# A change to a kernel

A Trainium2 kernel in raw Bass. Each change is traced through the code before it is run; then its result is given, and at the end why.

## The inputs

From the reference program:

~~~python
kernel_name = 'mk_gnn_resnorm_d4_gnn_r64_39b743'
~~~

The reference program's inputs, by name, type and shape:

~~~text
x: float32 [50000, 128]
src: int32 [25000]
dst: int32 [25000]
edge_weight: float32 [25000]
edge_weight1: float32 [25000, 1]
L0_gnn_W_edge: float32 [257, 128]
L0_gnn_b_edge: float32 [128]
L0_gnn_W_node: float32 [256, 128]
L0_gnn_b_node: float32 [128]
L1_gnn_q_w0: float32 [128, 128]
L1_gnn_q_b0: float32 [128]
L1_gnn_k_w0: float32 [128, 128]
L1_gnn_k_b0: float32 [128]
L1_gnn_v_w0: float32 [128, 128]
L1_gnn_v_b0: float32 [128]
L1_gnn_s_w0: float32 [128, 128]
L1_gnn_s_b0: float32 [128]
L1_gnn_q_w1: float32 [128, 128]
L1_gnn_q_b1: float32 [128]
L1_gnn_k_w1: float32 [128, 128]
L1_gnn_k_b1: float32 [128]
L1_gnn_v_w1: float32 [128, 128]
L1_gnn_v_b1: float32 [128]
L1_gnn_s_w1: float32 [128, 128]
L1_gnn_s_b1: float32 [128]
L2_gnn_W_l: float32 [128, 128]
L2_gnn_b_l: float32 [128]
L2_gnn_W_r: float32 [128, 128]
L2_gnn_b_r: float32 [128]
L2_gnn_W_e: float32 [1, 128]
L2_gnn_att: float32 [4, 32]
L2_gnn_bias: float32 [128]
L2_gnn_ln_w: float32 [128]
L2_gnn_ln_b: float32 [128]
L3_gnn_W: float32 [128, 128]
~~~

## The kernel

This version passes the check below. Parts that the changes do not touch are left out, as marked.

~~~python
from contextlib import ExitStack
import concourse.bass as bass
from concourse import mybir
from concourse.alu_op_type import AluOpType as ALU
F32 = mybir.dt.float32
BF16 = mybir.dt.bfloat16
I32 = mybir.dt.int32
U8 = mybir.dt.uint8
ACT = mybir.ActivationFunctionType
AX_X = mybir.AxisListType.X
P = 128
NODES, EDGES = 50000, 25000
TILE = 512
STEPS = 50
EDGE_ROWS = STEPS * TILE
# ... lines 16 to 18 left out
FAR = float(2 ** 100)
# ... lines 20 to 27 left out
        self.slot = c % 2
        self.half = i + (c - c % 2) // 2
# ... lines 30 to 48 left out
def wait(eng, sem, value):
    if not (isinstance(value, int) and value <= 0):
        eng.wait_ge(sem, value)
# ... lines 52 to 70 left out
def setup(nc, io, h):
    with ExitStack() as ctx:
# ... lines 73 to 96 left out
        def _(sp):
            def load(dst, src):
                sp.dma_start(dst, src).then_inc(loaded, 16)
# ... lines 100 to 123 left out
            sp.dma_start(io["far"], h.far[0:1, :]).then_inc(far_stored, 16)
            sp.wait_ge(far_stored, 16)
        @block.vector
        def _(dve):
# ... lines 128 to 149 left out
            link(nc.vector.tensor_tensor(h.w_lr[:, :], h.w["w_l"][:, :], h.w["w_r"][:, :], ALU.add))
# ... lines 151 to 162 left out
            def masks(t):
                now = t.tile(0)
                dve.wait_ge(dst_landed[now.slot], 16 * (now.half + 1))
# ... lines 166 to 177 left out
        def _(pool):
# ... lines 179 to 184 left out
            def scatter(t):
                now = t.tile(0)
                wait(pool, scattered[now.slot], 64 * now.half)
# ... lines 188 to 219 left out
def free_of_stores(eng, t, g, a, b, node_stored, edge_stored):
    if a == 0:
        wait(eng, node_stored[g.slot], 16 * g.half)
    if b == 3:
        e = Tile(g.i, g.c - 1)
        wait(eng, edge_stored[e.slot], 16 * e.half)
# ... lines 226 to 238 left out
def layer0(nc, io, h):
    with ExitStack() as ctx:
# ... lines 241 to 243 left out
        bank = lambda name: ctx.enter_context(nc.psum_tensor(name, [P, TILE], F32))
# ... lines 245 to 248 left out
        xsT, xdT = sb("xsT", [P, 2, TILE]), sb("xdT", [P, 2, TILE])
# ... lines 250 to 256 left out
        psT = [bank(f"psT{k}") for k in range(2)]
        psZ = bank("psZ")
        psY = [bank(f"psY{k}") for k in range(2)]
        psE = [bank(f"psE{k}") for k in range(2)]
# ... lines 261 to 263 left out
        (starts, ix_ready, found_kept, turned, turned_sb, erow_zero, z_ready, z01_ready, msg_ready, red_ready,
         yn_ready, ye_ready, yn01_ready, ye01_ready, lrn_ready, lre_ready, tn_ready, te_ready,
         en_ready, ee_ready, cn_ready, ce_ready, sq_ready, var_ready, lnv_ready, rstd_ready, out_ready) = map(sem, (
# ... lines 267 to 272 left out
        def _(pool):
            def step(t):
                now, last = t.tile(0), t.tile(1)
                if now:
                    s = now.slot
                    wait(pool, found_landed[s], 128 * now.half)
                    wait(pool, src_landed[s], 64 * now.half)
                    wait(pool, dst_landed[s], 64 * now.half)
# ... lines 281 to 294 left out
                if last:
                    pool.wait_ge(found_landed[last.slot], 128 * (last.half + 1))
# ... lines 297 to 315 left out
        def _(pe):
            def turn(k, now, rows, landed, count):
                pe.wait_ge(landed, count)
                wait(pe, turned_sb, 4 * now.n + k - 1)
# ... lines 320 to 322 left out
            def centred(dst, src):
                for o, x in zip(quarters(dst), quarters(src)):
                    ins = nc.tensor.matmul(o, x, h.w["center"][:, :], start=True, stop=True)
                return ins
            def step(t):
# ... lines 328 to 340 left out
                if now:
                    pe.wait_ge(turned_sb, 4 * now.n + 2)
                    pe.wait_ge(erow_landed[s], 16 * (now.half + 1))
# ... lines 344 to 348 left out
                    for b in range(2):
                        pe.wait_ge(turned_sb, 4 * now.n + 3 + b)
# ... lines 351 to 356 left out
                if last:
                    pe.wait_ge(te_ready, last.n + 1)
                    wait(pe, cn_ready, 2 * last.n + 1)
                    centred(psE[0], tT[:, 2, :]).then_inc(ee_ready, 1)
                if now:
                    for b in range(2):
# ... lines 363 to 367 left out
                        centred(psE[b], tT[:, b, :]).then_inc(en_ready, 1)
            run_steps(pe, 1, step)
        @block.scalar
        def _(act):
            nc.scalar.preload_act_table_set(LN_EXP)
            def step(t):
                now, last, (g, a, b) = t.tile(0), t.tile(1), t.group(1)
                if now:
                    s = now.slot
                    for k, dst in enumerate((xsT[:, s, :], xdT[:, s, :], xnT[:, s, 0, :], xnT[:, s, 1, :])):
# ... lines 378 to 384 left out
                        nc.scalar.activation(dst, psT[k % 2][:, :], ACT.Copy).then_inc(turned_sb, 1)
# ... lines 386 to 405 left out
                if last:
                    act.wait_ge(ee_ready, last.n + 1)
                    nc.scalar.activation(cen[:, g.slot, 2, :], psE[0][:, :], ACT.Copy).then_inc(ce_ready, 1)
                if now:
                    for k in range(2):
                        act.wait_ge(en_ready, 2 * now.n + 1 + k)
                        nc.scalar.activation(cen[:, g.slot, k, :], psE[k][:, :], ACT.Copy).then_inc(cn_ready, 1)
# ... lines 413 to 421 left out
        def _(dve):
            nc.vector.memset(erow[:, :, :], 0.0).then_inc(erow_zero, 1)
            def step(t):
# ... lines 425 to 438 left out
                if last:
                    dve.wait_ge(lre_ready, last.n + 1)
                    wait(dve, ee_ready, last.n)
                    nc.vector.tensor_tensor(tT[:, 2, :], lr[:, 2, :], xdT[:, last.slot, :],
                                            ALU.add).then_inc(te_ready, 1)
                if now:
# ... lines 445 to 455 left out
                    for k in range(2):
                        dve.wait_ge(lrn_ready, 2 * now.n + 1 + k)
                        wait(dve, en_ready, 2 * now.n - 1 + k)
# ... lines 459 to 462 left out
def gather_pair(nc, pool, h, now, table, ix, ix_ready, starts, xs, xd, src_landed, dst_landed, turned, per_step):
    s = now.slot
    wait(pool, src_landed[s], 64 * now.half)
    wait(pool, dst_landed[s], 64 * now.half)
# ... lines 467 to 475 left out
def conv(nc, io, h, layer):
    with ExitStack() as ctx:
# ... lines 478 to 481 left out
        bank = lambda name: ctx.enter_context(nc.psum_tensor(tag + name, [P, TILE], F32))
# ... lines 483 to 490 left out
        xsT, xdT = sb("xsT", [P, 2, TILE]), sb("xdT", [P, 2, TILE])
# ... lines 492 to 501 left out
        psT = [bank(f"psT{k}") for k in range(2)]
        psQ, psV, psA = bank("psQ"), bank("psV"), bank("psA")
        psE = [bank(f"psE{k}") for k in range(3)]
# ... lines 505 to 507 left out
        (starts, ix_ready, turned, turned_sb, q_ready, q_sb, k_ready, v_ready, kq_ready, a_ready, carry_ready, m_ready,
         drop_ready, dropm_ready, c_ready, u_ready, p_ready, pv_ready, den_ready, num_ready, lnd_ready, rden_ready,
         agg_ready, en_ready, ee_ready, pre_ready, pren_ready, pree_ready, sq_ready, var_ready, lnv_ready, rstd_ready,
         out_ready) = map(sem, (
             "starts", "ix_ready", "turned", "turned_sb", "q_ready", "q_sb", "k_ready", "v_ready", "kq_ready", "a_ready",
             "carry_ready", "m_ready", "drop_ready", "dropm_ready", "c_ready", "u_ready", "p_ready", "pv_ready",
             "den_ready", "num_ready", "lnd_ready", "rden_ready", "agg_ready", "en_ready", "ee_ready", "pre_ready",
# ... lines 515 to 543 left out
        def _(pe):
            def turn(k, now, rows, landed, count):
                pe.wait_ge(landed, count)
                wait(pe, turned_sb, 4 * now.n + k - 1)
                for o, x in zip(quarters(psT[k % 2]), quarters(rows)):
                    ins = nc.tensor.transpose(o, x, h.w["ident"][:, :])
                ins.then_inc(turned, 1)
            def step(t):
                now, last = t.tile(0), t.tile(1)
                if now:
                    s = now.slot
                    turn(0, now, xs[:, s, :], src_landed[s], 64 * (now.half + 1))
                    turn(1, now, xd[:, s, :], dst_landed[s], 64 * (now.half + 1))
                    turn(2, now, xn[:, s, 0, :], node_landed[s], 16 * (now.half + 1))
                    turn(3, now, xn[:, s, 1, :], node_landed[s], 16 * (now.half + 1))
                    pe.wait_ge(turned_sb, 4 * now.n + 2)
                    wait(pe, kq_ready, now.n)
                    nc.tensor.matmul(psQ[:, :], w_q[:, :], xdT[:, s, :], start=True, stop=True).then_inc(q_ready, 1)
                    for k in range(2):
                        pe.wait_ge(turned_sb, 4 * now.n + 3 + k)
                        wait(pe, pren_ready, 2 * now.n - 1 + k)
                        for o, x in zip(quarters(psE[k]), quarters(xnT[:, s, k, :])):
                            ins = nc.tensor.matmul(o, x, w_s[:, :], start=True, stop=True)
                        ins.then_inc(en_ready, 1)
                    pe.wait_ge(q_sb, now.n + 1)
                    nc.tensor.matmul(psQ[:, :], w_k[:, :], xsT[:, s, :], start=True, stop=True).then_inc(k_ready, 1)
                    wait(pe, pv_ready, now.n)
                    nc.tensor.matmul(psV[:, :], w_v[:, :], xsT[:, s, :], start=True, stop=True).then_inc(v_ready, 1)
                if last:
                    pe.wait_ge(agg_ready, last.n + 1)
                    wait(pe, pree_ready, last.n)
                    for o, x, y in zip(quarters(psE[2]), quarters(agg), quarters(xdT[:, last.slot, :])):
                        nc.tensor.matmul(o, x, to_rows[:, :], start=True, stop=False)
                        ins = nc.tensor.matmul(o, y, w_s[:, :], start=False, stop=True)
                    ins.then_inc(ee_ready, 1)
                if now:
                    pe.wait_ge(kq_ready, now.n + 1)
                    wait(pe, u_ready, now.n)
                    nc.tensor.matmul(psA[:, :], h.w["heads8"][:, :], kq[:, :], start=True, stop=True).then_inc(a_ready, 1)
            run_steps(pe, 1, step)
        @block.scalar
        def _(act):
            nc.scalar.preload_act_table_set(LN_EXP)
            def step(t):
                now, last, (g, a, b) = t.tile(0), t.tile(1), t.group(1)
                if now:
                    s = now.slot
                    for k, dst in enumerate((xsT[:, s, :], xdT[:, s, :])):
                        act.wait_ge(turned, 4 * now.n + k + 1)
                        if k == 0:
                            wait(act, v_ready, now.n - 1)
                        else:
                            wait(act, ee_ready, now.n - 1)
                        nc.scalar.activation(dst, psT[k][:, :], ACT.Copy).then_inc(turned_sb, 1)
                if last:
# ... lines 599 to 601 left out
                    act.wait_ge(u_ready, last.n + 1)
                    wait(act, pv_ready, last.n)
                    wait(act, den_ready, last.n)
                    nc.scalar.activation(p[:, :], u[:, :], ACT.Exp).then_inc(p_ready, 1)
                if now:
                    for k in range(2):
                        act.wait_ge(turned, 4 * now.n + k + 3)
                        wait(act, en_ready, 2 * now.n - 3 + k)
                        nc.scalar.activation(xnT[:, s, k, :], psT[k][:, :], ACT.Copy).then_inc(turned_sb, 1)
                    act.wait_ge(q_ready, now.n + 1)
                    wait(act, kq_ready, now.n)
                    nc.scalar.activation(q[:, :], psQ[:, :], ACT.Identity, bias=b_q).then_inc(q_sb, 1)
# ... lines 614 to 627 left out
                elif g:
# ... lines 629 to 636 left out
        def _(dve):
            nc.vector.memset(m[:, 0, 0:1], 0.0).then_inc(carry_ready, 1)
            def step(t):
                now, last, (g, a, b) = t.tile(0), t.tile(1), t.group(1)
                if last:
                    s = last.slot
                    dve.wait_ge(a_ready, last.n + 1)
                    dve.wait_ge(carry_ready, last.n + 1)
                    here = bass.ds(last.n * TILE, TILE)
                    nc.vector.tensor_tensor_scan(m[:, s, 1:TILE + 1], h.far[:, here], psA[:, :], m[:, s, 0:1],
# ... lines 647 to 649 left out
                    nc.vector.tensor_tensor(drop[:, :], m[:, s, 0:TILE], m[:, s, 1:TILE + 1],
                                            ALU.subtract).then_inc(drop_ready, 1)
                    wait(dve, p_ready, last.n)
                    nc.vector.tensor_tensor(u[:, :], psA[:, :], m[:, s, 1:TILE + 1], ALU.subtract).then_inc(u_ready, 1)
                    dve.wait_ge(drop_ready, last.n + 1)
                    wait(dve, c_ready, last.n)
                    nc.vector.scalar_tensor_tensor(out=dropm[:, :], in0=drop[:, :], scalar=0.0, in1=h.far[:, here],
# ... lines 657 to 661 left out
                    nc.vector.scalar_tensor_tensor(out=pv[:, :], in0=psV[:, :], scalar=b_v, in1=p[:, :],
                                                   op0=ALU.add, op1=ALU.mult).then_inc(pv_ready, 1)
# ... lines 664 to 670 left out
                    dve.wait_ge(pv_ready, last.n + 1)
# ... lines 672 to 678 left out
                if now:
                    dve.wait_ge(k_ready, now.n + 1)
                    dve.wait_ge(q_sb, now.n + 1)
                    wait(dve, a_ready, now.n)
                    nc.vector.scalar_tensor_tensor(out=kq[:, :], in0=psQ[:, :], scalar=b_k, in1=q[:, :],
                                                   op0=ALU.add, op1=ALU.mult).then_inc(kq_ready, 1)
                if last:
                    dve.wait_ge(rden_ready, last.n + 1)
                    dve.wait_ge(num_ready, last.n + 1)
                    wait(dve, ee_ready, last.n)
# ... lines 689 to 692 left out
                if g and layer:
                    wait(dve, out_ready, g.n - 1)
                    for k in range(a, b):
                        if k < 2:
                            dve.wait_ge(en_ready, 2 * now.n + 1 + k)
                            dve.wait_ge(x1n_landed[now.slot], 16 * (now.half + 1))
                        else:
                            dve.wait_ge(ee_ready, last.n + 1)
                            dve.wait_ge(x1e_landed[last.slot], 16 * (last.half + 1))
                        nc.vector.tensor_tensor(pre[:, g.slot, k, :], psE[k][:, :], x1r[:, g.slot, k, :],
# ... lines 703 to 710 left out
                elif g:
                    wait(dve, out_ready, g.n - 1)
                    for k in range(a, b):
                        if k < 2:
                            dve.wait_ge(en_ready, 2 * now.n + 1 + k)
                        else:
                            dve.wait_ge(ee_ready, last.n + 1)
                        nc.vector.tensor_tensor(by_row(pre[:, g.slot, k, :]), by_row(psE[k][:, :]),
# ... lines 719 to 721 left out
def layer2(nc, io, h):
    with ExitStack() as ctx:
# ... lines 724 to 726 left out
        bank = lambda name: ctx.enter_context(nc.psum_tensor("g_" + name, [P, TILE], F32))
# ... lines 728 to 730 left out
        xsT, xdT = sb("xsT", [P, 2, TILE]), sb("xdT", [P, 2, TILE])
        xn, xnT = sb("xn", [P, 2, 2, TILE]), sb("xnT", [P, 2, 2, TILE])
        erow = sb("erow", [P, 2, TILE])
        far = sb("far", [P, 2, TILE], BF16)
        z02, zs02, zl, zsl, lself, top = (sb(n, [P, TILE]) for n in ("z02", "zs02", "zl", "zsl", "lself", "top"))
        m = sb("m", [P, 2, TILE + 1])
        drop, dropm, c, u, us, p, ps = (sb(n, [P, TILE]) for n in ("drop", "dropm", "c", "u", "us", "p", "ps"))
        both, pv, pvs = (sb(n, [P, TILE]) for n in ("both", "pv", "pvs"))
        den, num = sb("den", [P, 2, TILE]), sb("num", [P, 2, TILE])
        rden, agg = sb("rden", [P, TILE]), sb("agg", [P, TILE])
        gT, x2r = sb("gT", [P, 3, TILE]), sb("x2r", [P, 2, 3, TILE])
        pre1, n1, affT, pre2 = (sb(n, [P, 3, TILE]) for n in ("pre1", "n1", "affT", "pre2"))
        x3o, x4o = sb("x3o", [P, 2, 3, TILE]), sb("x4o", [P, 2, 2, TILE])
        sq1, sq2, sq3 = sb("sq1", [P, 3, TILE]), sb("sq2", [P, 3, TILE]), sb("sq3", [P, 2, TILE])
# ... lines 745 to 750 stand in the diff
             "node_stored", "edge_stored", "out_stored")]
        (starts, starts_sp, ix_ready, turned, turned_sb, erow_zero, z_ready, zs_ready, z02_ready, zs02_ready, zl_ready, zsl_ready,
         y_ready, v_ready, s_ready, a_ready, as_ready, lself_ready, top_ready, carry_ready, m_ready, drop_ready,
         dropm_ready, u_ready, us_ready, c_ready, p_ready, ps_ready, both_ready, pv_ready, pvs_ready, ptot_ready,
         den_ready, num_ready, lnd_ready, rden_ready, agg_ready, gn_ready, ge_ready, en_ready, ee_ready, pre1n_ready,
         pre1e_ready, n1_ready, n1n_turned, n1e_turned, affn_ready, affe_ready, fn_ready, fe_ready, pre2n_ready,
         pre2e_ready, x3_ready, x4_ready) = map(sem, (
             "starts", "starts_sp", "ix_ready", "turned", "turned_sb", "erow_zero", "z_ready", "zs_ready", "z02_ready",
             "zs02_ready", "zl_ready", "zsl_ready", "y_ready", "v_ready", "s_ready", "a_ready", "as_ready",
             "lself_ready", "top_ready", "carry_ready", "m_ready", "drop_ready", "dropm_ready", "u_ready", "us_ready",
             "c_ready", "p_ready", "ps_ready", "both_ready", "pv_ready", "pvs_ready", "ptot_ready", "den_ready",
             "num_ready", "lnd_ready", "rden_ready", "agg_ready", "gn_ready", "ge_ready", "en_ready", "ee_ready",
             "pre1n_ready", "pre1e_ready", "n1_ready", "n1n_turned", "n1e_turned", "affn_ready", "affe_ready",
             "fn_ready", "fe_ready", "pre2n_ready", "pre2e_ready", "x3_ready", "x4_ready"))
# ... lines 765 to 772 left out
        def _(sp):
            sp.wait_ge(erow_zero, 1)
            def step(t):
                now, last, (g0, _, _), (g2, a2, b2), (g3, a3, b3) = (
                    t.tile(0), t.tile(1), t.group(0), t.group(3), t.group(4))
                if now:
# ... lines 779 to 786 left out
                    sp.dma_start(far[:, s, :], io["far"][:, bass.ds(now.n * TILE, TILE)].to_broadcast([P, TILE])
                                 ).then_inc(far_landed[s], 16)
                if g0:
                    wait(sp, pre2n_ready, 2 * g0.n - 2)
                    sp.sem_inc(starts_sp, 1)
                    wait(sp, pre2e_ready, g0.n - 2)
                    sp.sem_inc(starts_sp, 1)
                    if now:
                        sp.dma_start(x2r[:, g0.slot, 0:2, :], node_rows(table, now.n)).then_inc(x2n_landed[now.slot], 16)
                    if last:
                        sp.dma_start(by_row(x2r[:, g0.slot, 2, :]),
# ... lines 798 to 807 left out
        def _(pe):
            def turned_rows(dst, src):
                for o, x in zip(quarters(dst), quarters(src)):
                    ins = nc.tensor.transpose(o, x, h.w["ident"][:, :])
                return ins
            def centred(dst, src):
                for o, x in zip(quarters(dst), quarters(src)):
                    ins = nc.tensor.matmul(o, x, h.w["center"][:, :], start=True, stop=True)
                return ins
            def step(t):
                now, last, (g, a, b) = t.tile(0), t.tile(1), t.group(1)
                before, _, before_b = t.group(2)
                if now:
                    s = now.slot
                    for k, (rows, landed, count) in enumerate((
                            (xs[:, s, :], src_landed[s], 64), (xd[:, s, :], dst_landed[s], 64),
                            (xn[:, s, 0, :], node_landed[s], 16), (xn[:, s, 1, :], node_landed[s], 16))):
# ... lines 825 to 840 stand in the diff
                                     start=False, stop=True).then_inc(z_ready, 1)
                    wait(pe, gn_ready, 2 * now.n)
                    nc.tensor.matmul(psY[:, :], h.w_lr[:, :], xdT[:, s, :], start=True, stop=True).then_inc(zs_ready, 1)
                    wait(pe, pv_ready, now.n)
# ... lines 845 to 857 stand in the diff
                    for k in range(a, b):
                        if k == 2:
                            if a == 0:
                                pe.wait_ge(affn_ready, 2 * g.n + 1)
                            turned_rows(psT[0], n1[:, 2, :]).then_inc(n1e_turned, 1)
                        else:
# ... lines 864 to 900 stand in the diff
            nc.scalar.preload_act_table_set(LN_EXP)
            def step(t):
                now, last = t.tile(0), t.tile(1)
                (g0, a0, b0), (g1, a1, b1), (g2, a2, b2), (g3, a3, b3) = (t.group(k) for k in range(4))
                if now:
                    s = now.slot
                    for k, dst in enumerate((xsT[:, s, :], xdT[:, s, :])):
                        act.wait_ge(turned, 4 * now.n + k + 1)
                        wait(act, v_ready if k == 0 else s_ready, now.n - 1)
                        nc.scalar.activation(dst, psT[k][:, :], ACT.Copy).then_inc(turned_sb, 1)
                    for ps_, ready, count_ready, bias, dst, read in (
                            (psZ, z_ready, z02_ready, h.x2blr, z02, zl_ready),
                            (psY, zs_ready, zs02_ready, h.x2b_self, zs02, zsl_ready)):
                        act.wait_ge(ready, now.n + 1)
                        wait(act, read, now.n)
                        nc.scalar.activation(dst[:, :], ps_[:, :], ACT.Identity, bias=bias[:, :],
                                             scale=0.2).then_inc(count_ready, 1)
                nc.scalar.preload_act_table_set(LN_EXP)
                if last:
# ... lines 920 to 922 left out
                    act.wait_ge(u_ready, last.n + 1)
                    wait(act, pv_ready, last.n)
                    wait(act, both_ready, last.n)
                    nc.scalar.activation(p[:, :], u[:, :], ACT.Exp).then_inc(p_ready, 1)
                    act.wait_ge(us_ready, last.n + 1)
                    wait(act, pvs_ready, last.n)
                    nc.scalar.activation(ps[:, :], us[:, :], ACT.Exp).then_inc(ps_ready, 1)
                if now:
                    for k in range(2):
                        act.wait_ge(turned, 4 * now.n + k + 3)
                        wait(act, y_ready, 2 * now.n - 3 + k)
                        nc.scalar.activation(xnT[:, s, k, :], psT[k][:, :], ACT.Copy).then_inc(turned_sb, 1)
                for k, (g, a, b, used) in enumerate(((g1, a1, b1, n1_ready), (g2, a2, b2, x3_ready),
                                                     (g3, a3, min(b3, 2), x4_ready))):
                    if g and a < b:
                        act.wait_ge(var_ready[k], g.n + 1)
                        wait(act, rstd_ready[k], g.n)
                        nc.scalar.activation(lnv[k][:, 4 * a:4 * b], var[k][:, 4 * a:4 * b], ACT.Ln,
                                             bias=h.eps[:, :], scale=1.0 / P).then_inc(lnv_ready[k], 1)
                        act.wait_ge(lnv_ready[k], g.n + 1)
                        wait(act, used, g.n)
                        nc.scalar.activation(rstd[k][:, 4 * a:4 * b], lnv[k][:, 4 * a:4 * b], ACT.Exp,
                                             scale=-0.5).then_inc(rstd_ready[k], 1)
                if last:
                    act.wait_ge(den_ready, last.n + 1)
                    wait(act, agg_ready, last.n)
                    nc.scalar.activation(rden[:, :], den[:, last.slot, :], ACT.Ln,
                                         bias=h.den_eps[:, :]).then_inc(lnd_ready, 1)
                    act.wait_ge(lnd_ready, last.n + 1)
                    nc.scalar.activation(rden[:, :], rden[:, :], ACT.Exp, scale=-1.0).then_inc(rden_ready, 1)
                if g1:
                    for k in range(a1, b1):
                        if k == 2:
                            act.wait_ge(n1e_turned, g1.n)
                            wait(act, fe_ready, g1.n - 1)
                        else:
                            act.wait_ge(n1n_turned, 2 * g1.n + 1 + k)
                            wait(act, fn_ready, 2 * g1.n - 1 + k)
                        nc.scalar.activation(affT[:, k, :], psT[k % 2][:, :], ACT.Identity, bias=h.col("ln_b"),
                                             scale=h.col("ln_w")).then_inc(affe_ready if k == 2 else affn_ready, 1)
                if now:
                    for k, ps_ in enumerate((psZ, psY)):
                        act.wait_ge(y_ready, 2 * now.n + 1 + k)
                        wait(act, en_ready, 2 * now.n - 1 + k)
                        nc.scalar.activation(gT[:, k, :], ps_[:, :], ACT.Gelu, bias=h.bl_out[:, :],
                                             scale=1.0 / (1.0 + DEN_EPS)).then_inc(gn_ready, 1)
                if last:
                    act.wait_ge(agg_ready, last.n + 1)
                    wait(act, ee_ready, last.n)
                    nc.scalar.activation(gT[:, 2, :], agg[:, :], ACT.Gelu, bias=h.col("g_bias")).then_inc(ge_ready, 1)
# ... lines 973 to 977 left out
                if g1:
                    if a1 == 0:
                        act.wait_ge(pre2n_ready, 2 * g1.n + 2)
                    if b1 == 3:
                        act.wait_ge(pre2e_ready, g1.n)
                    wait(act, var_ready[1], g1.n)
                    nc.scalar.activation(sq2[:, a1:b1, :], pre2[:, a1:b1, :], ACT.Square).then_inc(sq_ready[1], 1)
                if g0:
                    if now:
                        act.wait_ge(pre1n_ready, 2 * now.n + 2)
                    if last:
                        act.wait_ge(pre1e_ready, last.n + 1)
                    wait(act, var_ready[0], g0.n)
                    nc.scalar.activation(sq1[:, a0:b0, :], pre1[:, a0:b0, :], ACT.Square).then_inc(sq_ready[0], 1)
            run_steps(act, 3, step)
        @block.vector
        def _(dve):
            nc.vector.memset(erow[:, :, :], 0.0).then_inc(erow_zero, 1)
            nc.vector.memset(m[:, 0, 0:1], 0.0).then_inc(carry_ready, 1)
            def scaled(k, g, dst, src, a, b, ready, factor=1.0):
                dve.wait_ge(rstd_ready[k], g.n + 1)
                scale = rstd[k][:, 4 * a:4 * b].rearrange("p (b o) -> p b o", o=1).to_broadcast([P, 4 * (b - a), P])
                nc.vector.scalar_tensor_tensor(out=by_row(dst.rearrange("p b n -> p (b n)")),
                                               in0=by_row(src.rearrange("p b n -> p (b n)")), scalar=factor,
                                               in1=scale, op0=ALU.mult, op1=ALU.mult).then_inc(ready, 1)
            def step(t):
                now, last = t.tile(0), t.tile(1)
                (g0, a0, b0), (g1, a1, b1), (g2, a2, b2), (g3, a3, b3) = (t.group(k) for k in range(4))
                if last:
                    s = last.slot
                    dve.wait_ge(a_ready, last.n + 1)
                    dve.wait_ge(lself_ready, last.n + 1)
                    wait(dve, m_ready, last.n)
                    nc.vector.tensor_tensor(top[:, :], psA[:, :], lself[:, :], ALU.max).then_inc(top_ready, 1)
                    dve.wait_ge(top_ready, last.n + 1)
                    dve.wait_ge(carry_ready, last.n + 1)
                    nc.vector.tensor_tensor_scan(m[:, s, 1:TILE + 1], far[:, s, :], top[:, :], m[:, s, 0:1],
                                                 ALU.add, ALU.max).then_inc(m_ready, 1)
                    dve.wait_ge(m_ready, last.n + 1)
                    wait(dve, dropm_ready, last.n)
                    nc.vector.tensor_tensor(drop[:, :], m[:, s, 0:TILE], m[:, s, 1:TILE + 1],
                                            ALU.subtract).then_inc(drop_ready, 1)
                    wait(dve, p_ready, last.n)
                    nc.vector.tensor_tensor(u[:, :], psA[:, :], m[:, s, 1:TILE + 1], ALU.subtract).then_inc(u_ready, 1)
                    dve.wait_ge(drop_ready, last.n + 1)
                    wait(dve, c_ready, last.n)
                    nc.vector.scalar_tensor_tensor(out=dropm[:, :], in0=drop[:, :], scalar=0.0, in1=far[:, s, :],
                                                   op0=ALU.min, op1=ALU.add).then_inc(dropm_ready, 1)
# ... lines 1026 to 1031 stand in the diff
                        wait(dve, rstd_ready[k], g.n)
# ... lines 1033 to 1045 stand in the diff
                    nc.vector.scalar_tensor_tensor(out=pv[:, :], in0=psV[:, :], scalar=h.col("b_l"), in1=p[:, :],
                                                   op0=ALU.add, op1=ALU.mult).then_inc(pv_ready, 1)
                    dve.wait_ge(ps_ready, last.n + 1)
                    wait(dve, num_ready, last.n)
                    nc.vector.scalar_tensor_tensor(out=pvs[:, :], in0=psS[:, :], scalar=h.col("b_l"), in1=ps[:, :],
                                                   op0=ALU.add, op1=ALU.mult).then_inc(pvs_ready, 1)
                    wait(dve, den_ready, last.n)
                    nc.vector.tensor_tensor(both[:, :], p[:, :], ps[:, :], ALU.add).then_inc(both_ready, 1)
                    dve.wait_ge(pv_ready, last.n + 1)
                    dve.wait_ge(pvs_ready, last.n + 1)
# ... lines 1056 to 1066 left out
                                                 0.0 if first else num[:, 1 - s, TILE - 1:TILE],
                                                 ALU.mult, ALU.add).then_inc(num_ready, 1)
                if g1:
                    wait(dve, n1n_turned, 2 * g1.n)
                    wait(dve, n1e_turned, g1.n - 1)
                    scaled(0, g1, n1[:, a1:b1, :], pre1[:, a1:b1, :], a1, b1, n1_ready)
                if g3 and a3 == 0:
                    wait(dve, out_stored[g3.slot], 16 * g3.half)
                    scaled(2, g3, x4o[:, g3.slot, :, :], x3o[:, g3.slot, 0:2, :], 0, 2, x4_ready, factor=2.0)
                if g2:
# ... lines 1077 to 1089 stand in the diff
                    wait(dve, ge_ready, last.n)
                    nc.vector.tensor_tensor(agg[:, :], num[:, last.slot, :], rden[:, :], ALU.mult).then_inc(agg_ready, 1)
                if g1:
                    wait(dve, sq_ready[1], g1.n)
# ... lines 1094 to 1111 stand in the diff
    with ExitStack() as ctx:
        ctx.enter_context(nc.cleanup_on_exit())
        sem = lambda name: nc.alloc_semaphore("f_" + name)
        sb = lambda name, shape, dt=F32: ctx.enter_context(nc.sbuf_tensor("f_" + name, shape, dt))
        bank = lambda name: ctx.enter_context(nc.psum_tensor("f_" + name, [P, TILE], F32))
        table = io["x3"]
        ix = sb("ix", [P, 2, 4], I32)
        to = sb("to", [P, 2, 4], I32)
        xs, x3r = sb("xs", [P, 2, TILE]), sb("x3r", [P, 2, TILE])
        red, reluT = sb("red", [P, 2, TILE]), sb("reluT", [P, TILE])
# ... lines 1122 to 1124 left out
        psT = [bank(f"psT{k}") for k in range(2)]
        psY, psE = bank("psY"), bank("psE")
# ... lines 1127 to 1134 left out
        def _(pool):
            def step(t):
                now, old = t.tile(0), t.tile(2)
                if now:
                    s = now.slot
                    wait(pool, src_landed[s], 64 * now.half)
# ... lines 1141 to 1147 left out
                if old:
                    s = old.slot
                    wait(pool, scattered[s], 64 * old.half)
# ... lines 1151 to 1169 left out
        def _(pe):
            def step(t):
                now, last = t.tile(0), t.tile(1)
                if now:
                    s = now.slot
                    pe.wait_ge(src_landed[s], 64 * (now.half + 1))
                    wait(pe, red_ready, now.n - 1)
                    for o, x in zip(quarters(psT[s]), quarters(xs[:, s, :])):
# ... lines 1178 to 1181 left out
                    nc.tensor.matmul(psY[:, :], h.w["w3t"][:, :], red[:, s, :], start=True, stop=True).then_inc(y_ready, 1)
                    pe.wait_ge(relu_ready, now.n + 1)
                    wait(pe, pre_ready, now.n)
                    for o, x in zip(quarters(psE), quarters(reluT)):
# ... lines 1186 to 1189 left out
        def _(act):
            nc.scalar.preload_act_table_set(LN_EXP)
            def step(t):
                now, last = t.tile(0), t.tile(1)
                if last:
                    act.wait_ge(var_ready, last.n + 1)
                    wait(act, rstd_ready, last.n)
                    nc.scalar.activation(lnv[:, :], var[:, :], ACT.Ln, bias=h.eps[:, :],
# ... lines 1198 to 1201 left out
                if now:
                    act.wait_ge(y_ready, now.n + 1)
                    wait(act, e_ready, now.n)
                    nc.scalar.activation(reluT[:, :], psY[:, :], ACT.Relu).then_inc(relu_ready, 1)
# ... lines 1206 to 1210 left out
        def _(dve):
            def step(t):
# ... lines 1213 to 1217 left out
                if now:
# ... lines 1219 to 1223 left out
                    nc.vector.tensor_tensor_scan(red[:, s, :], h.cont[:, bass.ds(now.n * TILE, TILE)], psT[s][:, :],
                                                 first, ALU.mult, ALU.add).then_inc(red_ready, 1)
                if last:
                    dve.wait_ge(rstd_ready, last.n + 1)
                    wait(dve, scattered[last.slot], 64 * last.half)
# ... lines 1229 to 1231 left out
                if now:
                    dve.wait_ge(e_ready, now.n + 1)
                    dve.wait_ge(x3_landed[s], 16 * (now.half + 1))
                    wait(dve, out_ready, now.n - 1)
                    nc.vector.scalar_tensor_tensor(out=pre[:, s, :], in0=x3r[:, s, :], scalar=2.0, in1=psE[:, :],
                                                   op0=ALU.mult, op1=ALU.add).then_inc(pre_ready, 1)
            run_steps(dve, 1, step)
def build(nc, io):
    with ExitStack() as ctx:
# ... lines 1241 to 1248 left out
        h.s1c, h.w_lr, h.att_m = square("s1c"), square("w_lr"), square("att_m")
# ... lines 1250 to 1252 left out
        h.blr, h.x2blr, h.bl_out = column("blr"), column("x2blr"), column("bl_out")
        h.b_self, h.x2b_self = column("b_self"), column("x2b_self")
# ... lines 1255 to 1258 left out
        with nc.sbuf_tensor("far", [P, EDGE_ROWS], BF16) as h.far:
# ... lines 1260 to 1265 left out
def layout(inputs):
# ... lines 1267 to 1275 left out
    dst = padded(a["dst"], NODES).astype(np.int32)
# ... lines 1277 to 1280 left out
    out = {
        "x0": rows_padded(a["x"], NODE_ROWS),
        "src": columns(src), "dst": columns(dst),
        "dst_next": columns(np.append(dst[1:], np.int32(-1))),
        "dst_flat": np.insert(dst, 0, np.int32(-1)).reshape(1, -1),
# ... lines 1286 to 1290 left out
        "w_l": a["L2_gnn_W_l"], "w_r": a["L2_gnn_W_r"], "w_e_row": a["L2_gnn_W_e"],
# ... lines 1292 to 1308 left out
def program(nc, shapes, kinds=None):
    io = {n: nc.dram_tensor(f"in_{n}", s, t, kind="ExternalInput").ap() for n, (s, t) in shapes.items()}
    for name in ("x1", "h1", "x2", "x3"):
        io[name] = nc.dram_tensor(f"table_{name}", (TABLE_ROWS, P), F32, kind=kinds or "Internal").ap()
    io["far"] = nc.dram_tensor("far_row", (1, EDGE_ROWS), BF16, kind="Internal").ap()
    io["row_of"] = nc.dram_tensor("row_of", (NODE_ROWS, 1), I32, kind=kinds or "Internal").ap()
    io["out"] = nc.dram_tensor("out", (NODE_ROWS, P), F32, kind="ExternalOutput").ap()
# ... lines 1316 to 1324 left out
~~~

## The check

Each version is built for the chip and then run in the instruction-level simulator with its race detector on. The run must end, and the outputs must be finite and agree with the reference within bounds. A version can fail by a data race, a semaphore race, a deadlock, NaN or inf, wrong values, a read of memory that it has not written, or a refusal by the build. The simulator fills memory that was never written with NaN and refuses most reads of bytes that still belong to an earlier tile.

## Change 1, to the kernel above

~~~diff
--- before.py
+++ after.py
@@ -745,6 +745,7 @@
         var, lnv, rstd = ([sb(f"{n}{k}", [P, 12]) for k in range(3)] for n in ("var", "lnv", "rstd"))
         psT = [bank(f"psT{k}") for k in range(2)]
         psZ, psY, psV, psS, psA, psE = (bank(n) for n in ("psZ", "psY", "psV", "psS", "psA", "psE"))
+        psF, psG = (psE, psT[1], psT[0]), (psT[1], psT[0], psE)
         (src_landed, dst_landed, node_landed, erow_landed, far_landed, x2n_landed, x2e_landed, node_stored,
          edge_stored, out_stored) = [[sem(f"{n}{s}") for s in range(2)] for n in (
              "src_landed", "dst_landed", "node_landed", "erow_landed", "far_landed", "x2n_landed", "x2e_landed",
@@ -825,16 +826,12 @@
                         pe.wait_ge(landed, count * (now.half + 1))
                         if k >= 2:
                             pe.wait_ge(turned_sb, 4 * now.n + k - 1)
-                        elif k == 1:
-                            wait(pe, affn_ready, 2 * now.n - 2)
-                            wait(pe, turned_sb, 4 * now.n)
                         else:
-                            wait(pe, affe_ready, now.n - 2)
-                            wait(pe, affn_ready, 2 * now.n - 2)
+                            wait(pe, pre1n_ready, 2 * now.n - k)
                         turned_rows(psT[k % 2], rows).then_inc(turned, 1)
                     pe.wait_ge(turned_sb, 4 * now.n + 2)
                     pe.wait_ge(erow_landed[s], 16 * (now.half + 1))
-                    wait(pe, lself_ready, now.n)
+                    wait(pe, gn_ready, 2 * now.n - 1)
                     nc.tensor.matmul(psZ[:, :], h.w["w_l"][:, :], xsT[:, s, :], start=True, stop=False)
                     nc.tensor.matmul(psZ[:, :], h.w["w_r"][:, :], xdT[:, s, :], start=False, stop=False)
                     nc.tensor.matmul(psZ[:, :], h.w_e_row[:, :], erow[:, s, :],
@@ -845,13 +842,15 @@
                     nc.tensor.matmul(psV[:, :], h.w["w_l"][:, :], xsT[:, s, :], start=True, stop=True).then_inc(v_ready, 1)
                     wait(pe, pvs_ready, now.n)
                     nc.tensor.matmul(psS[:, :], h.w["w_l"][:, :], xdT[:, s, :], start=True, stop=True).then_inc(s_ready, 1)
+                    pe.wait_ge(zsl_ready, now.n + 1)
+                    wait(pe, u_ready, now.n)
+                    nc.tensor.matmul(psA[:, :], h.att_m[:, :], zsl[:, :], start=True, stop=True).then_inc(as_ready, 1)
                     for k, (ps_, read) in enumerate(((psZ, zl_ready), (psY, zsl_ready))):
                         pe.wait_ge(turned_sb, 4 * now.n + 3 + k)
                         pe.wait_ge(read, now.n + 1)
                         nc.tensor.matmul(ps_[:, :], h.w["w_l"][:, :], xnT[:, s, k, :],
                                          start=True, stop=True).then_inc(y_ready, 1)
-                    pe.wait_ge(zl_ready, now.n + 1)
-                    wait(pe, u_ready, now.n)
+                    pe.wait_ge(lself_ready, now.n + 1)
                     nc.tensor.matmul(psA[:, :], h.att_m[:, :], zl[:, :], start=True, stop=True).then_inc(a_ready, 1)
                 if g:
                     pe.wait_ge(n1_ready, g.n + 1)
@@ -864,37 +863,27 @@
                             if now:
                                 pe.wait_ge(turned_sb, 4 * now.n + 3 + k)
                             turned_rows(psT[k], n1[:, k, :]).then_inc(n1n_turned, 1)
-                if now:
-                    pe.wait_ge(zsl_ready, now.n + 1)
-                    pe.wait_ge(gn_ready, 2 * now.n + 1)
-                    nc.tensor.matmul(psZ[:, :], h.att_m[:, :], zsl[:, :], start=True, stop=True).then_inc(as_ready, 1)
-                if g:
                     for k in range(a, b):
                         if k == 2:
                             pe.wait_ge(affe_ready, g.n)
-                            if a == 0:
-                                pe.wait_ge(pre2n_ready, 2 * g.n + 2)
-                            centred(psE, affT[:, 2, :]).then_inc(fe_ready, 1)
+                            centred(psF[2], affT[:, 2, :]).then_inc(fe_ready, 1)
                         else:
                             pe.wait_ge(affn_ready, 2 * g.n + 1 + k)
-                            wait(pe, pre2n_ready, 2 * g.n + k)
                             if k == 0:
-                                pe.wait_ge(pre1n_ready, 2 * g.n + 2)
-                            centred(psE, affT[:, k, :]).then_inc(fn_ready, 1)
-                if last:
-                    pe.wait_ge(ge_ready, last.n + 1)
-                    pe.wait_ge(pre2n_ready, 2 * g.n + 2)
-                    if b == 3:
-                        pe.wait_ge(pre2e_ready, g.n)
-                    centred(psE, gT[:, 2, :]).then_inc(ee_ready, 1)
+                                wait(pe, pre1e_ready, g.n)
+                            centred(psF[k], affT[:, k, :]).then_inc(fn_ready, 1)
                 if now:
                     for k in range(2):
                         pe.wait_ge(gn_ready, 2 * now.n + 1 + k)
-                        if k == 1:
-                            pe.wait_ge(pre1n_ready, 2 * now.n + 1)
-                        elif last:
-                            pe.wait_ge(pre1e_ready, last.n + 1)
-                        centred(psE, gT[:, k, :]).then_inc(en_ready, 1)
+                        if k == 0:
+                            wait(pe, pre2n_ready, 2 * now.n)
+                        else:
+                            wait(pe, pre2e_ready, now.n - 1)
+                        centred(psG[k], gT[:, k, :]).then_inc(en_ready, 1)
+                if last:
+                    pe.wait_ge(ge_ready, last.n + 1)
+                    pe.wait_ge(pre2n_ready, 2 * g.n + 1)
+                    centred(psG[2], gT[:, 2, :]).then_inc(ee_ready, 1)
             run_steps(pe, 2, step)
         @block.scalar
         def _(act):
@@ -1026,6 +1015,14 @@
                     wait(dve, ps_ready, last.n)
                     nc.vector.tensor_tensor(us[:, :], lself[:, :], m[:, s, 1:TILE + 1], ALU.subtract).then_inc(us_ready, 1)
                     nc.vector.tensor_copy(m[:, 1 - s, 0:1], m[:, s, TILE:TILE + 1]).then_inc(carry_ready, 1)
+                if now:
+                    for ps_, ready, bias, low, dst, done, used in (
+                            (psY, zs02_ready, h.b_self, zs02, zsl, zsl_ready, as_ready),
+                            (psZ, z02_ready, h.blr, z02, zl, zl_ready, a_ready)):
+                        dve.wait_ge(ready, now.n + 1)
+                        wait(dve, used, now.n)
+                        nc.vector.scalar_tensor_tensor(out=dst[:, :], in0=ps_[:, :], scalar=bias[:, :], in1=low[:, :],
+                                                       op0=ALU.add, op1=ALU.max).then_inc(done, 1)
                 for k, (g, a, b, sq) in enumerate(((g1, a1, b1, sq1), (g2, a2, b2, sq2), (g3, a3, min(b3, 2), sq3))):
                     if g and a < b:
                         dve.wait_ge(sq_ready[k], g.n + 1)
@@ -1033,13 +1030,12 @@
                         nc.vector.tensor_reduce(var[k][:, 4 * a:4 * b], by_row(sq[:, a:b, :].rearrange(
                             "p b n -> p (b n)")), AX_X, ALU.add).then_inc(var_ready[k], 1)
                 if now:
-                    for ps_, ready, bias, low, dst, done, used in (
-                            (psZ, z02_ready, h.blr, z02, zl, zl_ready, a_ready),
-                            (psY, zs02_ready, h.b_self, zs02, zsl, zsl_ready, as_ready)):
-                        dve.wait_ge(ready, now.n + 1)
-                        wait(dve, used, now.n)
-                        nc.vector.scalar_tensor_tensor(out=dst[:, :], in0=ps_[:, :], scalar=bias[:, :], in1=low[:, :],
-                                                       op0=ALU.add, op1=ALU.max).then_inc(done, 1)
+                    dve.wait_ge(as_ready, now.n + 1)
+                    dve.wait_ge(far_landed[now.slot], 16 * (now.half + 1))
+                    wait(dve, us_ready, now.n)
+                    nc.vector.scalar_tensor_tensor(out=lself[:, :], in0=far[:, now.slot, :], scalar=FAR, in1=psA[:, :],
+                                                   op0=ALU.add, op1=ALU.subtract, reverse1=True
+                                                   ).then_inc(lself_ready, 1)
                 if last:
                     dve.wait_ge(p_ready, last.n + 1)
                     wait(dve, ptot_ready, last.n)
@@ -1077,13 +1073,6 @@
                     free_of_stores(dve, t, g2, a2, b2, node_stored, edge_stored)
                     wait(dve, x4_ready, g2.n - 1)
                     scaled(1, g2, x3o[:, g2.slot, a2:b2, :], pre2[:, a2:b2, :], a2, b2, x3_ready)
-                if now:
-                    dve.wait_ge(as_ready, now.n + 1)
-                    dve.wait_ge(far_landed[now.slot], 16 * (now.half + 1))
-                    wait(dve, us_ready, now.n)
-                    nc.vector.scalar_tensor_tensor(out=lself[:, :], in0=far[:, now.slot, :], scalar=FAR, in1=psZ[:, :],
-                                                   op0=ALU.add, op1=ALU.subtract, reverse1=True
-                                                   ).then_inc(lself_ready, 1)
                 if last:
                     dve.wait_ge(rden_ready, last.n + 1)
                     dve.wait_ge(num_ready, last.n + 1)
@@ -1094,18 +1083,18 @@
                     wait(dve, x3_ready, g1.n)
                     for k in range(a1, b1):
                         dve.wait_ge(fe_ready if k == 2 else fn_ready, g1.n if k == 2 else 2 * g1.n + 1 + k)
-                        nc.vector.tensor_tensor(pre2[:, k, :], psE[:, :], x2r[:, g1.slot, k, :],
+                        nc.vector.tensor_tensor(pre2[:, k, :], psF[k][:, :], x2r[:, g1.slot, k, :],
                                                 ALU.add).then_inc(pre2e_ready if k == 2 else pre2n_ready, 1)
                 if g0:
                     wait(dve, n1_ready, g0.n)
-                    for k in [x for x in (2, 0, 1) if a0 <= x < b0]:
+                    for k in range(a0, b0):
                         if k == 2:
                             dve.wait_ge(ee_ready, last.n + 1)
                             dve.wait_ge(x2e_landed[last.slot], 16 * (last.half + 1))
                         else:
                             dve.wait_ge(en_ready, 2 * now.n + 1 + k)
                             dve.wait_ge(x2n_landed[now.slot], 16 * (now.half + 1))
-                        nc.vector.tensor_tensor(pre1[:, k, :], psE[:, :], x2r[:, g0.slot, k, :],
+                        nc.vector.tensor_tensor(pre1[:, k, :], psG[k][:, :], x2r[:, g0.slot, k, :],
                                                 ALU.add).then_inc(pre1e_ready if k == 2 else pre1n_ready, 1)
             run_steps(dve, 3, step)
 def layer3(nc, io, h):
~~~

### Trace

1. Hunks of the diff, in order, all in `layer2`.
   - a. `psF` and `psG` are new tuples over existing banks `psE`, `psT[0]`, `psT[1]`; no new bank.
   - b. PE front: the waits before turns 0 and 1 become `pre1n_ready` at `2 * now.n - k`; the wait before the `psZ` matmul becomes `gn_ready` at `2 * now.n - 1`.
   - c. PE: the `as_ready` matmul moves from `psZ` to `psA` and sits after the `psS` matmul; the `psA` matmul of `zl` now waits on `lself_ready`.
   - d. PE tail: `centred` targets become `psF[k]` and `psG[k]`; the `ee_ready` product goes last.
   - e. DVE: `zsl`, then `zl`, move ahead of the variance reductions.
   - f. DVE: the `lself` block moves up to where they stood, ahead of the `pv` block, and reads `psA`.
   - g. DVE: the old `lself` block is removed after `x3o`.
   - h. DVE: `pre2` reads `psF[k]`, `pre1` reads `psG[k]`, and the order becomes 0, 1, 2.

2. Hunk b, bank hand-over. Is `psT[0]` free before turn 0 of tile n? Its last writer in tile n-1 is `psG[1]`, read by the `pre1` add with k = 1, which brings `pre1n_ready` to 2(n-1)+2 = 2n. Turn 0 waits for 2n. For `psT[1]` the last writer is `psG[0]`, read at count 2n-1, and turn 1 waits for 2n-1. With n = 0 both waits vanish through `wait`; with n = 1 they are 2 and 1; with n = 49 they are 98 and 97. Both closed.

3. Hunk b, `psZ`. The last reader of tile n-1 is now `nc.scalar.activation(gT[:, k, :], ps_[:, :], ACT.Gelu...` with k = 0, count 2(n-1)+1 = 2n-1. The new wait has that number. The earlier readers of that bank, `z02` and `zl`, come before the `psZ` product of `xnT`, which waits `zl_ready`. Closed.

4. Hunk c, data in `psA`. Is the bank free when the `zsl` product is written? The old contents, tile n-1's scores, are read by `top` and by `u`; `wait(pe, u_ready, now.n)` asks for the later of the two on the DVE. The second write, of `zl`, waits `lself_ready` at n+1, so the read by the `lself` instruction is over. `zl` itself is complete through `pe.wait_ge(read, now.n + 1)` with `read = zl_ready` in the loop just before. As to contents and banks this holds.

5. Hunk f, data in `lself`. Tile n-1's `lself` is read by `top` and by `us`; the overwrite waits `us_ready` at n. The operands are `far` in SBUF and `psA` in PSUM, one PSUM tensor input, as the Trainium skill's PSUM page allows for VectorE. Closed for the data; the new place in the queue remains to be checked against the waits around it.

6. Queue positions of hunks c and f. The PE issues, in a step with tile n: turns, `z_ready`, `zs_ready`, then `wait(pe, pv_ready, now.n)` before the `psV` product, then `wait(pe, pvs_ready, now.n)` before the `psS` product, and only then the new lines `pe.wait_ge(zsl_ready, now.n + 1)` and the product that increments `as_ready`. The DVE issues: the `last` block (`top` through the carry copy), `zsl` and `zl`, variance reductions, then `dve.wait_ge(as_ready, now.n + 1)` and `lself`, then `if last:` with `p_ready` and the `pv` and `pvs` instructions. Can the DVE reach `pv` of tile n-1 before the PE needs it?

7. First trips by hand, with `last` the tile one step behind.
   - Step 0: n = 0 and there is no `last`. `wait(pe, pv_ready, 0)` and `wait(pe, pvs_ready, 0)` are skipped by the `value <= 0` test, so `psV`, `psS` and the `zsl` product run, `as_ready` = 1, `lself_ready` = 1, and the `zl` product brings `a_ready` to 1. The DVE passes `as_ready >= 1`. The `pv` block is skipped for want of `last`, so `pv_ready` stays 0.
   - Step 1: n = 1, `last.n` = 0. The PE reaches `wait(pe, pv_ready, 1)` with the value 0 and stops there. Its next `as_ready` increment, to 2, lies behind that wait. The DVE runs `top`, the scan, `drop`, `u`, `us` and the carry, then `zsl` and `zl`, and reaches `dve.wait_ge(as_ready, 2)` with the value 1. The increment of `pv_ready` to 1 lies behind that wait, in the `if last:` block.
   So the PE waits for `pv_ready` = 1, which only the DVE past `as_ready` = 2 can give, and the DVE waits for `as_ready` = 2, which only the PE past `pv_ready` = 1 can give.

8. Could another increment or a different order break the cycle? The printed increments of `pv_ready` and `as_ready` are one each per tile in this layer, on DVE and PE. Program order on one queue is not overtaken by a wait: the Trainium skill's TensorE page allows only LDWEIGHTS to be pulled ahead, with MATMULs in program order, and VectorE is strict FIFO. Before the change `lself` stood after `pv` and `pvs` on the DVE, so its wait lay behind both increments. The `psS` wait on `pvs_ready` closes the same loop a second time, since `pvs` too follows `lself`.

9. Remaining places. Hunk d: `psF[0]` on `psE` follows the previous step's `psG[2]`, read at `pre1e_ready` = g.n, which the k = 0 wait requires. `psG[0]` on `psT[1]` waits `pre2n_ready` at 2n, the count of tile n-1's k = 1 add; `psG[1]` on `psT[0]` waits `pre2e_ready` at n-1. `psG[2]` on `psE` waits for `pre2n_ready` at `2 * g.n + 1`, the k = 0 read of `psF[0]`. Hunk h reads in the same order as the PE writes. The numbers of tail and adds agree; no second fault shows.

10. Weighing. The bank and data hand-overs close by their counts. The cycle of step 7 depends on no timing: in step 1 of layer 2 each engine holds the increment the other asks for. No race or wrong value comes ahead of it in the changed lines. The forecast is that the run stops with PE and DVE waiting on each other.

Verdict before the run: it deadlocks (chance of passing: 3 in 100).

### Result

The version deadlocked.

~~~text
DeadlockException: Deadlock detected!
simulate(): machine quiescent with 17 timeline(s) still parked — deadlock:
  Core 0: PE waits for DVE, DVE waits for PE.
  The program has branches, so an instruction said to be still to come may never run.
  Core 0: PE is stuck at I-6355 (Matmult, kernel.py:842): g_pv_ready (Sem149) is 0 and must be >= 1. DVE I-7852 (TensorScalarPtr, kernel.py:1042) would add 1, but comes 2 instructions after I-7849, where DVE is stuck; 7 more instructions would add to it.
  Core 0: DVE is stuck at I-7849 (EventSemaphore, just before kernel.py:1036): g_as_ready (Sem136) is 1 and must be >= 2. PE I-6360 (Matmult, kernel.py:847) would add 1, but comes 3 instructions after I-6355, where PE is stuck; 6 more instructions would add to it.
  Core 0: PL is stuck at I-5843 (EventSemaphore, just before kernel.py:474): g_turned (Sem123) i
~~~

## Trying a fix

Steps 6 to 8 found it. PE at I-6355 has `g_pv_ready` 0, wants 1; I-7852 lies behind DVE's stop at I-7849, where `g_as_ready` is 1, wants 2, from I-6360. The cut PL entry likely follows. Issuing the `zsl` product before both waits opens both loops.

~~~diff
--- before.py
+++ after.py
@@ -839,11 +839,11 @@
                     wait(pe, gn_ready, 2 * now.n)
                     nc.tensor.matmul(psY[:, :], h.w_lr[:, :], xdT[:, s, :], start=True, stop=True).then_inc(zs_ready, 1)
+                    pe.wait_ge(zsl_ready, now.n + 1)
+                    wait(pe, u_ready, now.n)
+                    nc.tensor.matmul(psA[:, :], h.att_m[:, :], zsl[:, :], start=True, stop=True).then_inc(as_ready, 1)
                     wait(pe, pv_ready, now.n)
                     nc.tensor.matmul(psV[:, :], h.w["w_l"][:, :], xsT[:, s, :], start=True, stop=True).then_inc(v_ready, 1)
                     wait(pe, pvs_ready, now.n)
                     nc.tensor.matmul(psS[:, :], h.w["w_l"][:, :], xdT[:, s, :], start=True, stop=True).then_inc(s_ready, 1)
-                    pe.wait_ge(zsl_ready, now.n + 1)
-                    wait(pe, u_ready, now.n)
-                    nc.tensor.matmul(psA[:, :], h.att_m[:, :], zsl[:, :], start=True, stop=True).then_inc(as_ready, 1)
                     for k, (ps_, read) in enumerate(((psZ, zl_ready), (psY, zsl_ready))):
                         pe.wait_ge(turned_sb, 4 * now.n + 3 + k)
~~~

`zsl` needs only `zs_ready`, through `zs02_ready`, and precedes `pv` on the DVE; `u_ready` at n comes from the block before it. So `as_ready` reaches n + 1, `lself` runs, and `pv` and `pvs` follow and free `psV` and `psS`. The bank guards move with the product and no count changes. The tail hand-overs of `psF` and `psG` recount as closed; what remains is a second fault in layer 2 or in left-out lines that the stop hid. Chance of passing: 88 in 100.

The patched version passed the check.

The run confirms that issuing the `zsl` product first breaks both loops, and that no second fault stops this check; the patched version was not run on a chip. It cures the fault. It gives up `psV` and `psS` running before `zsl` is ready. By the printed waits, moving `lself` behind `pvs` would also open both loops, against hunk f; that version was not run. The forecast's "needs only `zs_ready`" is false: `wait(dve, used, now.n)` also asks for `as_ready` at n, already given.

## Why change 1 failed

The deciding rule comes from the code and the message: one engine's queue is in order, so an increment behind an unmet wait cannot come. Before the change, `lself` and its `as_ready` wait stood behind `pv` and `pvs` on the DVE.

A chip would hang too (not run): the Trainium skill's page on debugging hangs lists an unsatisfiable set of semaphore waits as a cause.

The trace in hindsight. The forecast before the first run was right. Steps 6 and 7 decided it, and both hold. Recounted: turn 0 and turn 1 wait for 2 and 1 at n = 1 and for 98 and 97 at n = 49, and the `psZ` wait of 2n-1 matches the k = 0 Gelu. Step 8's second closing through `pvs_ready` follows from the code, though the message reports the first wait met. The failing run did not exercise the bank hand-overs of steps 2 to 5 and 9 beyond the second tile; the patched version keeps their counts and ran to the end.

To carry over. When a block with a wait is moved earlier on one engine, list the increments now behind that wait and check whether the other engine, before giving the awaited increment, waits for any of them, directly or through a third engine, from the first trip where the waits are not skipped.
